# A change to a kernel

A Trainium2 kernel in raw Bass. Each change is traced through the code before it is run; then its result is given, and at the end why.

## The inputs

From the reference program:

~~~python
kernel_name = 'mk_adj_preln_d1_adj_r2_5dbf74'
_drawn_inputs = setup_inputs
def setup_inputs(seed: int=0):
    np.random.seed(seed)
    _w = jnp.asarray
    def _rec_inputs():
        import jax
        import jax.numpy as jnp
        _gk = jax.random.key(seed)
        x = 7.22e-05 + 1 * jax.random.normal(jax.random.fold_in(_gk, 1), (32, 256, 256), jnp.float32)
        _a = jax.random.bernoulli(jax.random.fold_in(_gk, 2), 0.0625, (256, 256))
        _a = jnp.logical_or(_a, jnp.swapaxes(_a, -1, -2))
        _a = jnp.logical_or(_a, jnp.eye(256, dtype=bool))
        _af = _a.astype(jnp.float32)
        _af = _af * jax.random.uniform(jax.random.fold_in(_gk, 3), (256, 256), jnp.float32, 0.05, 0.00390622)
        adj = _af
        return (x, adj)
    x, adj = _rec_inputs()
    def _L0_gnn_setup():
        import jax, jax.numpy as jnp
        import numpy as np
        B, N, D, T = (64, 128, 256, 3)
        def _lin(v, W, b):
            return jnp.einsum('...i,oi->...o', v, W) + b
        key = jax.random.key(seed)
        ks = jax.random.split(key, 12)
        s2 = 1.0 / np.sqrt(2 * D)
        s1 = 1.0 / np.sqrt(D)
        return {'x': jax.random.normal(ks[0], (B, N, D), jnp.float32), 'in_mat': jax.random.uniform(ks[1], (N, N), jnp.float32) / N, 'out_mat': jax.random.uniform(ks[2], (N, N), jnp.float32) / N, 'w3_w': jax.random.normal(ks[3], (D, 2 * D), jnp.float32) * s2, 'w3_b': jnp.zeros((D,), jnp.float32), 'u3_w': jax.random.normal(ks[4], (D, D), jnp.float32) * s1, 'u3_b': jnp.zeros((D,), jnp.float32), 'w4_w': jax.random.normal(ks[5], (D, 2 * D), jnp.float32) * s2, 'w4_b': jnp.zeros((D,), jnp.float32), 'w5_w': jax.random.normal(ks[6], (D, 2 * D), jnp.float32) * s2, 'w5_b': jnp.zeros((D,), jnp.float32), 'u5_w': jax.random.normal(ks[7], (D, D), jnp.float32) * s1, 'u5_b': jnp.zeros((D,), jnp.float32)}
    _L0_gnn_all = _L0_gnn_setup()
    _L0_gnn_in = {k: v for k, v in _L0_gnn_all.items() if k in ('w3_w', 'w3_b', 'u3_w', 'u3_b', 'w4_w', 'w4_b', 'w5_w', 'w5_b', 'u5_w', 'u5_b')}
    del _L0_gnn_all
    return {'x': x, 'adj': adj, 'L0_gnn_w3_w': _L0_gnn_in['w3_w'], 'L0_gnn_w3_b': _L0_gnn_in['w3_b'], 'L0_gnn_u3_w': _L0_gnn_in['u3_w'], 'L0_gnn_u3_b': _L0_gnn_in['u3_b'], 'L0_gnn_w4_w': _L0_gnn_in['w4_w'], 'L0_gnn_w4_b': _L0_gnn_in['w4_b'], 'L0_gnn_w5_w': _L0_gnn_in['w5_w'], 'L0_gnn_w5_b': _L0_gnn_in['w5_b'], 'L0_gnn_u5_w': _L0_gnn_in['u5_w'], 'L0_gnn_u5_b': _L0_gnn_in['u5_b']}
def setup_inputs(seed=0):
    import zlib
    import numpy as np
    out = dict(_drawn_inputs(seed))
    spreads = {'L0_gnn_w3_b': (0.0, 0.417),
     'L0_gnn_u3_b': (0.0, 0.345),
     'L0_gnn_w4_b': (0.0, 0.8),
     'L0_gnn_w5_b': (0.0, 0.1),
     'L0_gnn_u5_b': (0.0, 0.1)}
    factors = {}
    for name, (base, spread) in spreads.items():
        noise = np.random.default_rng([zlib.crc32(name.encode()), seed]).standard_normal(out[name].shape)
        drawn = base * np.exp(spread * noise) if base else spread * noise
        out[name] = jnp.asarray(drawn.astype(out[name].dtype))
    for name, factor in factors.items():
        out[name] = (out[name] * factor).astype(out[name].dtype)
    return out
~~~

## The kernel

This version passes the check below.

~~~python
from contextlib import ExitStack
import concourse.bass as bass
from concourse import mybir
F32 = mybir.dt.float32
F32R = mybir.dt.float32r
ALU = mybir.AluOpType
ACT = mybir.ActivationFunctionType
P = 128
EPS = 1e-5
STEPS = 3
STREAMS = 2
QD = 4
QP = 32
def gated_graph_network(nc, x, adj, w3_w, w3_b, u3_w, u3_b, w4_w, w4_b, w5_w, w5_b, u5_w, u5_b, out):
    B, N, D = x.shape
    KC = D // P
    NC = N // P
    GB = 2
    COLS = GB * N
    RC = GB * NC
    GROUPS = B // GB
    ROUNDS = GROUPS // STREAMS
    TPR = STEPS * STREAMS
    RUN = RC * KC * QP
    TURN = 16
    SPILL = 16 * QD
    assert KC == 2 and NC == 2 and COLS == 512 and GROUPS % STREAMS == 0 and STREAMS == 2 and RUN == 256
    x_groups = x.rearrange("(g b) (p c) d -> g p b c d", b=GB, p=P)
    out_groups = out.rearrange("(g b) (p c) d -> g p b c d", b=GB, p=P)
    h_scratch = nc.dram_tensor("h_scratch", [QD, QP, QD, RUN], F32).ap()
    h0_scratch = nc.dram_tensor("h0_scratch", [QD, QP, QD, RUN], F32).ap()
    with ExitStack() as ctx:
        def sb(name, shape, dt=F32):
            return ctx.enter_context(nc.sbuf_tensor(name, shape, dt))
        def sem(name):
            return ctx.enter_context(nc.semaphore(name))
        def per_stream(name, shape, dt=F32):
            return [sb(f"{name}{s}", shape, dt) for s in range(STREAMS)]
        MATS = ("adj", "u3", "u5", "w4", "w3", "w5")
        sources = {"adj": adj, "u3": u3_w, "w3": w3_w, "w4": w4_w, "w5": w5_w, "u5": u5_w}
        folded = ("w4", "w3", "w5")
        paired = ("adj", "u3", "u5")
        WARM_TURNS = 10
        SPARE_TURNS = 6
        rows = {m: sb(f"rows_{m}", [P, 2, sources[m].shape[1]]) for m in MATS}
        hi = {m: sb(f"{m}_hi", [P, 2, 256], F32R) for m in MATS}
        lo = {m: sb(f"{m}_lo", [P, 2, 256], F32R) for m in MATS}
        identity = sb("identity", [P, P])
        bias_cols = sb("bias_cols", [P, 5, KC])
        gate_bias = sb("gate_bias", [P, 4, KC])
        table_warm = sb("table_warm", [P, 1])
        eps_tile = sb("eps_tile", [P, RC])
        minus_half = sb("minus_half", [P, RC])
        minus_one = sb("minus_one", [P, RC])
        x_in = per_stream("x_in", [P, RC, D])
        x_out = per_stream("x_out", [P, RC, D])
        stats = per_stream("stats", [P, RC, 6])
        mean_var = per_stream("mean_var", [P, RC, 2])
        var_eps = per_stream("var_eps", [P, RC])
        inv_std = per_stream("inv_std", [P, RC])
        mean_scaled = per_stream("mean_scaled", [P, RC])
        shift = per_stream("shift", [P, RC])
        h0_rows = per_stream("h0_rows", [P, RC, D])
        h0_t = per_stream("h0_t", [P, QD, RUN])
        h0_blocks = sb("h0_blocks", [P, QD, RUN])
        h_blocks = sb("h_blocks", [P, QD, RUN])
        h_rows = sb("h_rows", [P, QD, RUN])
        nat_hi = per_stream("nat_hi", [P, RC, D], F32R)
        nat_lo = per_stream("nat_lo", [P, RC, D], F32R)
        h_t = per_stream("h_t", [P, KC, COLS])
        state_hi = per_stream("state_hi", [P, KC, COLS], F32R)
        state_lo = per_stream("state_lo", [P, KC, COLS], F32R)
        shared = sb("shared", [P, KC, COLS])
        z_gate = sb("z_gate", [P, KC, COLS])
        not_z = sb("not_z", [P, KC, COLS])
        kept_h = sb("kept_h", [P, KC, COLS])
        agg_hi = sb("agg_hi", [P, KC, COLS], F32R)
        agg_lo = sb("agg_lo", [P, KC, COLS], F32R)
        r_gate = sb("r_gate", [P, KC, COLS])
        rh_hi = sb("rh_hi", [P, KC, COLS], F32R)
        rh_lo = sb("rh_lo", [P, KC, COLS], F32R)
        cand = sb("cand", [P, KC, COLS])
        def bank_pair(name):
            return [ctx.enter_context(nc.psum_tensor(f"{name}{c}", [P, 512], F32)) for c in range(2)]
        agg_ps = bank_pair("agg_ps")
        z_ps = bank_pair("z_ps")
        r_ps = bank_pair("r_ps")
        cand_ps = bank_pair("cand_ps")
        mat_loaded = {m: sem(f"{m}_loaded") for m in MATS}
        bias_loaded = sem("bias_loaded")
        x_loaded = [sem(f"x_loaded{s}") for s in range(STREAMS)]
        first_x_loaded = [sem(f"first_x_loaded{b}") for b in range(GB)]
        residual_loaded = [sem(f"residual_loaded{s}") for s in range(STREAMS)]
        stored = [sem(f"stored{s}") for s in range(STREAMS)]
        consts_set = sem("consts_set")
        blank_set = sem("blank_set")
        identity_set = sem("identity_set")
        folded_sum = {m: sem(f"{m}_folded_sum") for m in folded}
        mat_turned = {m: sem(f"{m}_turned") for m in MATS}
        mat_hi_set = {m: sem(f"{m}_hi_set") for m in MATS}
        mat_lo_set = {m: sem(f"{m}_lo_set") for m in MATS}
        bias_set = sem("bias_set")
        first_stats_done = sem("first_stats_done")
        first_mean_var_done = sem("first_mean_var_done")
        first_var_eps_done = sem("first_var_eps_done")
        first_inv_std_done = sem("first_inv_std_done")
        first_scale_done = sem("first_scale_done")
        first_nat_hi_done = sem("first_nat_hi_done")
        centred_done = sem("centred_done")
        stats_done = sem("stats_done")
        mean_var_done = sem("mean_var_done")
        ln_chain = sem("ln_chain")
        ln_scale_done = sem("ln_scale_done")
        h0_done = sem("h0_done")
        h0_turned = sem("h0_turned")
        h0_t_saved = sem("h0_t_saved")
        h0_blocks_done = sem("h0_blocks_done")
        h0_landed = sem("h0_landed")
        out_done = sem("out_done")
        shared_mm = sem("shared_mm")
        agg_mm = sem("agg_mm")
        z_mm = sem("z_mm")
        r_mm = sem("r_mm")
        cand_mm = sem("cand_mm")
        turned_mm = sem("turned_mm")
        shared_saved = sem("shared_saved")
        agg_hi_done = sem("agg_hi_done")
        agg_lo_done = sem("agg_lo_done")
        z_done = sem("z_done")
        r_pre_done = sem("r_pre_done")
        r_done = sem("r_done")
        rh_done = sem("rh_done")
        rh_hi_done = sem("rh_hi_done")
        rh_lo_done = sem("rh_lo_done")
        cand_done = sem("cand_done")
        kept_done = sem("kept_done")
        z_cand_done = sem("z_cand_done")
        h_done = sem("h_done")
        h_blocks_done = sem("h_blocks_done")
        h_landed = sem("h_landed")
        h_spilled = sem("h_spilled")
        h0_spilled = sem("h0_spilled")
        state_hi_done = sem("state_hi_done")
        state_lo_done = sem("state_lo_done")
        nat_hi_done = sem("nat_hi_done")
        nat_lo_done = sem("nat_lo_done")
        def count(q, c):
            return 2 * q + (c + 1)
        def whole(q):
            return q + 1
        def run_slots(slot, engine):
            slot(1, 1, 0, False, True)
            with nc.Fori(0, ROUNDS - 1, engines=(engine.engine,), hint_back_edge=True) as i:
                for j in range(STREAMS, TPR + STREAMS):
                    slot(TPR * i + j, j, i, False, True)
            for j in range(STREAMS, TPR):
                slot(TPR * (ROUNDS - 1) + j, j, ROUNDS - 1, False, False)
        LAST = TPR * ROUNDS - 1
        def last_part(b, o):
            return KC * LAST + KC * b + o + 1
        def last_bank(b, o):
            return (cand_ps, r_ps)[b][o][:, 0:N]
        def last_turned(b, c):
            return (agg_ps, z_ps)[b][c]
        def place(j):
            return j % STREAMS, (j // STREAMS) % STEPS
        def prep_bank(m):
            return (*z_ps, *r_ps[::-1], *agg_ps)[MATS.index(m)]
        def by_quadrant(ap):
            return ap.rearrange("p (r m i) -> p r m i", r=RC, m=QD)
        def first_state(s, c):
            return h0_t[s][:].rearrange("p m (r k i) -> p k r m i", r=RC, k=KC)[:, c]
        def landed_rows(b):
            return h_rows[:].rearrange("p a (r f) -> p r a f", r=RC)[:, NC * b:NC * (b + 1)]
        def in_order(ap):
            return ap.rearrange("p r (a f) -> p r a f", a=QD)
        block = ctx.enter_context(nc.Block())
        @block.sync
        def _(sp):
            def load_x(g, s):
                sp.dma_start(x_in[s][:].rearrange("p (b c) d -> p b c d", b=GB),
                             x_groups[g]).then_inc(x_loaded[s], 16)
            def load_mat(m):
                sp.dma_start(rows[m][:], sources[m].rearrange("(p c) k -> p c k", c=2)).then_inc(mat_loaded[m], 16)
            for b in range(GB):
                sp.dma_start(x_in[0][:, NC * b:NC * (b + 1)], x_groups[0][:, b]).then_inc(first_x_loaded[b], 16)
            load_mat("w4")
            for s in range(STREAMS):
                sp.sem_inc(stored[s], 16)
            for semaphore, turns in ((h0_blocks_done, KC), (h0_spilled, SPILL), (h0_landed, TURN)):
                sp.sem_inc(semaphore, turns)
            load_mat("w3")
            load_x(1, 1)
            load_mat("w5")
            for n, b in enumerate((w3_b, u3_b, w4_b, w5_b, u5_b)):
                sp.dma_start(bias_cols[:, n], b.rearrange("(p c) -> p c", c=KC)).then_inc(bias_loaded, 16)
            def turn_rows(p):
                sp.wait_ge(h_blocks_done, count(p, KC - 1))
                for a in range(QD):
                    sp.dma_start(h_scratch[:, :, a].rearrange("m i e -> i m e"),
                                 h_blocks[QP * a:QP * (a + 1)]).then_inc(h_spilled, 16)
                sp.wait_ge(h_spilled, SPILL * (p + 1))
                sp.dma_start(h_rows[:].rearrange("p a e -> p (a e)"),
                             h_scratch.rearrange("m i a e -> (m i) (a e)")).then_inc(h_landed, 16)
            def turn_first(u, s):
                sp.wait_ge(h0_blocks_done, KC * u)
                for m in range(QD):
                    sp.dma_start(h0_scratch[:, :, m].rearrange("a i e -> i a e"),
                                 h0_blocks[QP * m:QP * (m + 1)]).then_inc(h0_spilled, 16)
                sp.wait_ge(h0_spilled, SPILL * u)
                sp.dma_start(h0_t[s][:].rearrange("p m e -> p (m e)"),
                             h0_scratch.rearrange("a i m e -> (a i) (m e)")).then_inc(h0_landed, 16)
            def refill(u, s):
                sp.wait_ge(h0_done, u - 1)
                sp.wait_ge(nat_hi_done, GB)
                load_x(u, s)
            def load_residual(u, s, i):
                sp.wait_ge(stored[s], 16 * i + 16)
                sp.dma_start(x_out[s][:].rearrange("p (b c) d -> p b c d", b=GB),
                             x_groups[u]).then_inc(residual_loaded[s], 16)
            def store(u, s):
                sp.wait_ge(out_done, 2 * u + 2)
                sp.dma_start(out_groups[u], x_out[s][:].rearrange("p (b c) d -> p b c d", b=GB)
                             ).then_inc(stored[s], 16)
            def slot(q, j, i, first, more):
                back, back_t = place(j - 1)
                last_step = back_t == STEPS - 1
                if j == 2 and more:
                    for s in range(STREAMS):
                        refill(STREAMS * i + (STREAMS + s), s)
                if j in (3, 4):
                    load_residual(STREAMS * i + (j - 3), j - 3, i)
                turn_rows(q - 1)
                if j in (4, 5) and more:
                    turn_first(STREAMS * i + (STREAMS + j - 4), j - 4)
                if last_step:
                    store(STREAMS * i + back, back)
            run_slots(slot, sp)
            sp.wait_ge(out_done, 2 * (GROUPS - 1) + NC)
            sp.dma_start(out_groups[GROUPS - 1][:, 0], x_out[1][:, 0:NC]).then_inc(stored[1], 16)
            sp.wait_ge(out_done, 2 * (GROUPS - 1) + NC + 1)
            sp.dma_start(out_groups[GROUPS - 1][:, 1, 0], x_out[1][:, NC]).then_inc(stored[1], 16)
            sp.wait_ge(stored[0], 16 * ROUNDS + 16)
            sp.wait_ge(stored[1], 16 * ROUNDS + 48)
        @block.gpsimd
        def _(pool):
            nc.gpsimd.memset(identity[:], 0.0).then_inc(consts_set, 1)
            nc.gpsimd.memset(eps_tile[:], EPS).then_inc(consts_set, 1)
            nc.gpsimd.memset(minus_half[:], -0.5).then_inc(consts_set, 1)
            nc.gpsimd.memset(minus_one[:], -1.0).then_inc(consts_set, 1)
            pool.wait_ge(consts_set, 4)
            nc.gpsimd.affine_select(out=identity[:], in_=identity[:], compare_op=ALU.not_equal, fill=1.0,
                                    base=0, pattern=[[-1, P]], channel_multiplier=1).then_inc(identity_set, 1)
            def fold(m):
                pool.wait_ge(mat_loaded[m], 16)
                nc.gpsimd.tensor_tensor(rows[m][:, :, 0:D], rows[m][:, :, 0:D], rows[m][:, :, D:2 * D],
                                        ALU.add).then_inc(folded_sum[m], 1)
            def sum_biases():
                pool.wait_ge(bias_loaded, 80)
                for gate, (a, b) in enumerate(((0, 1), (2, 1), (3, 4))):
                    nc.gpsimd.tensor_tensor(gate_bias[:, gate], bias_cols[:, a], bias_cols[:, b],
                                            ALU.add).then_inc(bias_set, 1)
                pool.wait_ge(bias_set, 3)
                nc.gpsimd.tensor_tensor(gate_bias[:, 3], gate_bias[:, 0], minus_one[:, 0:KC],
                                        ALU.mult).then_inc(bias_set, 1)
            def ln_scale(n, s):
                pool.wait_ge(mean_var_done, n + 1)
                nc.gpsimd.tensor_tensor(var_eps[s][:], mean_var[s][:, :, 1], eps_tile[:], ALU.add).then_inc(ln_chain, 1)
                pool.wait_ge(ln_chain, 3 * n + 1)
                nc.gpsimd.tensor_tensor(inv_std[s][:], var_eps[s][:], minus_half[:], ALU.pow).then_inc(ln_chain, 1)
                pool.wait_ge(ln_chain, 3 * n + 2)
                nc.gpsimd.tensor_tensor(mean_scaled[s][:], mean_var[s][:, :, 0], inv_std[s][:],
                                        ALU.mult).then_inc(ln_chain, 1)
                pool.wait_ge(ln_chain, 3 * n + 3)
                nc.gpsimd.tensor_tensor(shift[s][:], mean_scaled[s][:], minus_one[:],
                                        ALU.mult).then_inc(ln_scale_done, 1)
            def first_inv_std(n, s, part):
                pool.wait_ge(first_var_eps_done, n)
                span = slice(part[0], part[-1] + 1)
                nc.gpsimd.tensor_tensor(inv_std[s][:, span], var_eps[s][:, span], minus_half[:, span],
                                        ALU.pow).then_inc(first_inv_std_done, 1)
            def centre(n, s, part):
                pool.wait_ge(first_scale_done, n)
                for rc in part:
                    ins = nc.gpsimd.tensor_scalar(h0_rows[s][:, rc], x_in[s][:, rc], inv_std[s][:, rc:rc + 1],
                                                  shift[s][:, rc:rc + 1], ALU.mult, ALU.add)
                ins.then_inc(centred_done if n == 1 else h0_done, 1)
            for b in range(GB):
                half = range(NC * b, NC * (b + 1))
                first_inv_std(b + 1, 0, half)
                centre(b + 1, 0, half)
            pool.wait_ge(nat_lo_done, GB)
            fold("w3")
            fold("w5")
            sum_biases()
            first_inv_std(GB + 1, 1, range(RC))
            centre(GB + 1, 1, range(RC))
            with pool.Fori(0, ROUNDS - 1) as i:
                for s in range(STREAMS):
                    ln_scale(STREAMS * i + s, s)
        @block.scalar
        def _(act):
            act.dma_start(rows["adj"][:], adj.rearrange("(p c) k -> p c k", c=2)).then_inc(mat_loaded["adj"], 16)
            act.dma_start(rows["u3"][:], u3_w.rearrange("(p c) k -> p c k", c=2)).then_inc(mat_loaded["u3"], 16)
            act.dma_start(rows["u5"][:], u5_w.rearrange("(p c) k -> p c k", c=2)).then_inc(mat_loaded["u5"], 16)
            act.wait_ge(blank_set, 1)
            nc.scalar.activation(table_warm[:], table_warm[:], ACT.Sigmoid)
            def normalise(s):
                for rc in range(RC):
                    ins = nc.scalar.activation(h0_rows[s][:, rc], x_in[s][:, rc], ACT.Relu,
                                               bias=shift[s][:, rc:rc + 1], scale=inv_std[s][:, rc:rc + 1])
                ins.then_inc(h0_done, 1)
            def first_rows_hi(u, s):
                act.wait_ge(h0_done, u + 1)
                for b in range(GB):
                    part = slice(NC * b, NC * (b + 1))
                    nc.scalar.activation(nat_hi[s][:, part], h0_rows[s][:, part], ACT.Copy).then_inc(nat_hi_done, 1)
            def first_state_hi(s):
                for c in range(KC):
                    nc.scalar.activation(by_quadrant(state_hi[s][:, c]), first_state(s, c),
                                         ACT.Copy).then_inc(state_hi_done, 1)
            def update_cand(p):
                for c in range(KC):
                    act.wait_ge(cand_mm, count(p, c))
                    nc.scalar.activation(cand[:, c], cand_ps[c][:], ACT.Tanh,
                                         bias=gate_bias[:, 2, c:c + 1]).then_inc(cand_done, 1)
            def save_agg_hi(q):
                for c in range(KC):
                    act.wait_ge(agg_mm, count(q, c))
                    nc.scalar.activation(agg_hi[:, c], agg_ps[c][:], ACT.Copy).then_inc(agg_hi_done, 1)
            def save_shared(q, c):
                act.wait_ge(shared_mm, count(q, c))
                nc.scalar.activation(shared[:, c], z_ps[c][:], ACT.Copy).then_inc(shared_saved, 1)
            def reset_gate(q):
                for c in range(KC):
                    act.wait_ge(r_pre_done, count(q, c))
                    nc.scalar.activation(r_gate[:, c], r_gate[:, c], ACT.Sigmoid,
                                         bias=gate_bias[:, 1, c:c + 1]).then_inc(r_done, 1)
            def save_rh_hi(q):
                for c in range(KC):
                    act.wait_ge(rh_done, count(q, c))
                    nc.scalar.activation(rh_hi[:, c], r_gate[:, c], ACT.Copy).then_inc(rh_hi_done, 1)
            def z_sigmoids(q, c):
                act.wait_ge(z_mm, count(q, c))
                nc.scalar.activation(z_gate[:, c], z_ps[c][:], ACT.Sigmoid, bias=gate_bias[:, 0, c:c + 1])
                nc.scalar.activation(not_z[:, c], z_ps[c][:], ACT.Sigmoid, scale=-1.0,
                                     bias=gate_bias[:, 3, c:c + 1]).then_inc(z_done, 1)
            def slot(q, j, i, first, more):
                s, t = place(j)
                back, back_t = place(j - 1)
                last_step = back_t == STEPS - 1
                u_next = STREAMS * i + (STREAMS + back)
                update_cand(q - 1)
                if j == 1:
                    relu_first_state(1, r_ps)
                save_agg_hi(q)
                if not last_step:
                    for c in range(KC):
                        act.wait_ge(h_done, count(q - 1, c))
                        nc.scalar.activation(state_hi[back][:, c], h_t[back][:, c], ACT.Copy).then_inc(state_hi_done, 1)
                for c in range(KC):
                    save_shared(q, c)
                reset_gate(q)
                save_rh_hi(q)
                act.wait_ge(kept_done, count(q - 1, KC - 1))
                act.wait_ge(z_cand_done, count(q - 1, KC - 1))
                z_sigmoids(q, 0)
                if last_step and more:
                    first_rows_hi(u_next, back)
                if not last_step:
                    act.wait_ge(h_landed, TURN * q)
                    for b in range(GB):
                        nc.scalar.activation(in_order(nat_hi[back][:, NC * b:NC * (b + 1)]), landed_rows(b),
                                             ACT.Copy).then_inc(nat_hi_done, 1)
                z_sigmoids(q, 1)
                if last_step and more:
                    act.wait_ge(h0_landed, TURN * u_next)
                    first_state_hi(back)
                if more and j in (STEPS, STEPS + 1):
                    act.wait_ge(ln_scale_done, STREAMS * i + (1 + j - STEPS))
                    normalise(j - STEPS)
            def mat_hi(m):
                act.wait_ge(mat_turned[m], 1)
                nc.scalar.activation(hi[m][:].rearrange("p k o -> p (k o)"), prep_bank(m)[:],
                                     ACT.Copy).then_inc(mat_hi_set[m], 1)
            def first_nat_hi(b):
                act.wait_ge(first_scale_done, b + 1)
                for c in range(NC):
                    rc = NC * b + c
                    nc.scalar.activation(nat_hi[0][:, rc], x_in[0][:, rc], ACT.Relu, bias=shift[0][:, rc:rc + 1],
                                         scale=inv_std[0][:, rc:rc + 1]
                                         ).then_inc(nat_hi_done if c == NC - 1 else first_nat_hi_done, 1)
            def relu_state_hi(q, banks):
                for c in range(KC):
                    act.wait_ge(h0_turned, count(q, c))
                    nc.scalar.activation(state_hi[q][:, c], banks[c][:], ACT.Relu).then_inc(state_hi_done, 1)
            def relu_first_state(q, banks):
                for c in range(KC):
                    act.wait_ge(state_lo_done, count(q, c))
                    nc.scalar.activation(first_state(q, c), by_quadrant(banks[c][:]), ACT.Relu).then_inc(h0_t_saved, 1)
            mat_hi("adj")
            first_nat_hi(0)
            mat_hi("u3")
            first_nat_hi(1)
            mat_hi("u5")
            relu_state_hi(0, cand_ps)
            save_agg_hi(0)
            mat_hi("w4")
            save_shared(0, 0)
            mat_hi("w3")
            save_shared(0, 1)
            mat_hi("w5")
            relu_first_state(0, cand_ps)
            act.wait_ge(bias_set, 4)
            reset_gate(0)
            z_sigmoids(0, 0)
            save_rh_hi(0)
            act.wait_ge(h0_done, 2)
            for b in range(GB):
                part = slice(NC * b, NC * (b + 1))
                nc.scalar.activation(nat_hi[1][:, part], h0_rows[1][:, part], ACT.Relu).then_inc(nat_hi_done, 1)
            z_sigmoids(0, 1)
            relu_state_hi(1, r_ps)
            run_slots(slot, act)
            for b in range(GB):
                for o in range(KC):
                    cols_b = slice(N * b, N * (b + 1))
                    act.wait_ge(cand_mm, last_part(b, o))
                    nc.scalar.activation(cand[:, o, cols_b], last_bank(b, o), ACT.Tanh,
                                         bias=gate_bias[:, 2, o:o + 1]).then_inc(cand_done, 1)
            act.wait_ge(out_done, 2 * (GROUPS - 1) + KC * NC)
            act.dma_start(out_groups[GROUPS - 1][:, 1, 1], x_out[1][:, NC + 1]).then_inc(stored[1], 16)
        @block.vector
        def _(dve):
            nc.vector.memset(table_warm[:], 0.0).then_inc(blank_set, 1)
            def layernorm_stats(s, loads):
                dve.wait_ge(x_loaded[s], 16 * loads)
                for rc in range(RC):
                    ins = nc.vector.bn_stats(stats[s][:, rc], x_in[s][:, rc])
                ins.then_inc(stats_done, 1)
            def layernorm_mean_var(s):
                for rc in range(RC):
                    ins = nc.vector.bn_aggr(mean_var[s][:, rc], stats[s][:, rc])
                ins.then_inc(mean_var_done, 1)
            def first_blocks(u, s):
                dve.wait_ge(h0_done, u + 1)
                for k in range(KC):
                    nc.vector.transpose(h0_blocks[:].rearrange("p a (r k i) -> p k r a i", r=RC, k=KC)[:, k],
                                        h0_rows[s][:].rearrange("p r (a j k) -> p k r a j", a=QD, k=KC)[:, k]
                                        ).then_inc(h0_blocks_done, 1)
            def first_rows_lo(q, s):
                for b in range(GB):
                    dve.wait_ge(nat_hi_done, count(q, b))
                    part = slice(NC * b, NC * (b + 1))
                    nc.vector.tensor_tensor(nat_lo[s][:, part], h0_rows[s][:, part],
                                            nat_hi[s][:, part].bitcast(F32), ALU.subtract).then_inc(nat_lo_done, 1)
            def first_state_lo(q, s):
                for c in range(KC):
                    dve.wait_ge(state_hi_done, count(q, c))
                    nc.vector.tensor_tensor(by_quadrant(state_lo[s][:, c]), first_state(s, c),
                                            by_quadrant(state_hi[s][:, c].bitcast(F32)),
                                            ALU.subtract).then_inc(state_lo_done, 1)
            def update(p, s):
                for c in range(KC):
                    dve.wait_ge(cand_done, count(p, c))
                    nc.vector.tensor_tensor(cand[:, c], z_gate[:, c], cand[:, c], ALU.mult).then_inc(z_cand_done, 1)
                    dve.wait_ge(kept_done, count(p, c))
                    dve.wait_ge(z_cand_done, count(p, c))
                    nc.vector.tensor_tensor(h_t[s][:, c], kept_h[:, c], cand[:, c], ALU.add).then_inc(h_done, 1)
            def blocks_of_h(p, s):
                for c in range(KC):
                    dve.wait_ge(h_done, count(p, c))
                    nc.vector.transpose(h_blocks[:].rearrange("p m (r j k) -> p k r m j", r=RC, k=KC)[:, c],
                                        by_quadrant(h_t[s][:, c])).then_inc(h_blocks_done, 1)
            def save_agg_lo(q):
                for c in range(KC):
                    dve.wait_ge(agg_hi_done, count(q, c))
                    nc.vector.tensor_tensor(agg_lo[:, c], agg_ps[c][:], agg_hi[:, c].bitcast(F32),
                                            ALU.subtract).then_inc(agg_lo_done, 1)
            def r_sum(q, c):
                dve.wait_ge(r_mm, count(q, c))
                dve.wait_ge(shared_saved, count(q, c))
                nc.vector.tensor_tensor(r_gate[:, c], r_ps[c][:], shared[:, c], ALU.add).then_inc(r_pre_done, 1)
            def reset_state(q, old):
                for c in range(KC):
                    dve.wait_ge(r_done, count(q, c))
                    nc.vector.tensor_tensor(by_quadrant(r_gate[:, c]), by_quadrant(r_gate[:, c]), old(c),
                                            ALU.mult).then_inc(rh_done, 1)
            def save_rh_lo(q):
                dve.wait_ge(rh_hi_done, count(q, KC - 1))
                nc.vector.tensor_tensor(rh_lo[:], r_gate[:], rh_hi[:].bitcast(F32), ALU.subtract).then_inc(rh_lo_done, 1)
            def keep_state(q, old):
                for c in range(KC):
                    dve.wait_ge(z_done, count(q, c))
                    nc.vector.tensor_tensor(by_quadrant(kept_h[:, c]), by_quadrant(not_z[:, c]), old(c),
                                            ALU.mult).then_inc(kept_done, 1)
            def slot(q, j, i, first, more):
                s, t = place(j)
                back, back_t = place(j - 1)
                last_step = back_t == STEPS - 1
                update(q - 1, back)
                if j == 1:
                    save_agg_lo(q)
                blocks_of_h(q - 1, back)
                if j > 1:
                    save_agg_lo(q)
                if not last_step:
                    for c in range(KC):
                        dve.wait_ge(state_hi_done, count(q + 1, c))
                        nc.vector.tensor_tensor(state_lo[back][:, c], h_t[back][:, c],
                                                state_hi[back][:, c].bitcast(F32),
                                                ALU.subtract).then_inc(state_lo_done, 1)
                if j in (4, 5) and more:
                    dve.wait_ge(h0_landed, TURN * (STREAMS * i + (STREAMS + j - 5)))
                    first_blocks(STREAMS * i + (STREAMS + j - 4), j - 4)
                def old(c):
                    return first_state(s, c) if t == 0 else by_quadrant(h_t[s][:, c])
                for c in range(KC):
                    r_sum(q, c)
                reset_state(q, old)
                if j in (2, 3) and more:
                    layernorm_stats(j - 2, i + (2 if j == 3 else 1))
                    dve.wait_ge(stats_done, STREAMS * i + (j - 1))
                save_rh_lo(q)
                if j in (2, 3) and more:
                    layernorm_mean_var(j - 2)
                if last_step and more:
                    first_rows_lo(q + 1, back)
                if not last_step:
                    for b in range(GB):
                        dve.wait_ge(nat_hi_done, count(q + 1, b))
                        nc.vector.tensor_tensor(in_order(nat_lo[back][:, NC * b:NC * (b + 1)]), landed_rows(b),
                                                in_order(nat_hi[back][:, NC * b:NC * (b + 1)].bitcast(F32)),
                                                ALU.subtract).then_inc(nat_lo_done, 1)
                keep_state(q, old)
                if last_step and not first:
                    dve.wait_ge(residual_loaded[back], 16 * i + 16)
                    dve.wait_ge(h_landed, TURN * q)
                    for b in range(GB):
                        mine = in_order(x_out[back][:, NC * b:NC * (b + 1)])
                        nc.vector.tensor_tensor(mine, landed_rows(b), mine, ALU.add).then_inc(out_done, 1)
                if last_step and more:
                    first_state_lo(q + 1, back)
            def mat_lo(m):
                dve.wait_ge(mat_hi_set[m], 1)
                nc.vector.tensor_tensor(lo[m][:].rearrange("p k o -> p (k o)"), prep_bank(m)[:],
                                        hi[m][:].rearrange("p k o -> p (k o)").bitcast(F32),
                                        ALU.subtract).then_inc(mat_lo_set[m], 1)
            def first_stats(s, part):
                for rc in part:
                    nc.vector.bn_stats(stats[s][:, rc], x_in[s][:, rc]).then_inc(first_stats_done, 1)
            def first_var_eps(n, s, part):
                dve.wait_ge(first_stats_done, (NC, RC, 2 * RC)[n - 1])
                for rc in part:
                    ins = nc.vector.bn_aggr(mean_var[s][:, rc], stats[s][:, rc])
                ins.then_inc(first_mean_var_done, 1)
                dve.wait_ge(first_mean_var_done, n)
                span = slice(part[0], part[-1] + 1)
                nc.vector.tensor_scalar(var_eps[s][:, span], mean_var[s][:, span, 1], EPS, None,
                                        ALU.add).then_inc(first_var_eps_done, 1)
            def first_shift(n, s, part):
                dve.wait_ge(first_inv_std_done, n)
                span = slice(part[0], part[-1] + 1)
                nc.vector.scalar_tensor_tensor(shift[s][:, span], mean_var[s][:, span, 0], -1.0, inv_std[s][:, span],
                                               ALU.mult, ALU.mult).then_inc(first_scale_done, 1)
            def relu_nat_lo(q, b):
                if q == 0:
                    dve.wait_ge(centred_done if b == 0 else h0_done, 1)
                dve.wait_ge(nat_hi_done, count(q, b))
                part = slice(NC * b, NC * (b + 1))
                nc.vector.scalar_tensor_tensor(nat_lo[q][:, part], h0_rows[q][:, part], 0.0,
                                               nat_hi[q][:, part].bitcast(F32), ALU.max,
                                               ALU.subtract).then_inc(nat_lo_done, 1)
            def relu_state_lo(q, banks):
                for c in range(KC):
                    dve.wait_ge(state_hi_done, count(q, c))
                    nc.vector.scalar_tensor_tensor(state_lo[q][:, c], banks[c][:], 0.0, state_hi[q][:, c].bitcast(F32),
                                                   ALU.max, ALU.subtract).then_inc(state_lo_done, 1)
            halves = [range(NC * b, NC * (b + 1)) for b in range(GB)]
            dve.wait_ge(first_x_loaded[0], 16)
            first_stats(0, halves[0])
            first_var_eps(1, 0, halves[0])
            dve.wait_ge(first_x_loaded[1], 16)
            first_stats(0, halves[1][:1])
            first_shift(1, 0, halves[0])
            first_stats(0, halves[1][1:])
            first_var_eps(2, 0, halves[1])
            mat_lo("adj")
            relu_nat_lo(0, 0)
            first_shift(2, 0, halves[1])
            dve.wait_ge(mat_loaded["w4"], 16)
            nc.vector.tensor_tensor(rows["w4"][:, :, 0:D], rows["w4"][:, :, 0:D], rows["w4"][:, :, D:2 * D],
                                    ALU.add).then_inc(folded_sum["w4"], 1)
            mat_lo("u3")
            relu_nat_lo(0, 1)
            relu_state_lo(0, cand_ps)
            save_agg_lo(0)
            mat_lo("w4")
            mat_lo("u5")
            dve.wait_ge(x_loaded[1], 16)
            first_stats(1, range(RC))
            mat_lo("w3")
            first_var_eps(3, 1, range(RC))
            r_sum(0, 0)
            first_shift(3, 1, range(RC))
            r_sum(0, 1)
            mat_lo("w5")
            dve.wait_ge(h0_t_saved, KC)
            reset_state(0, lambda c: first_state(0, c))
            save_rh_lo(0)
            for b in range(GB):
                relu_nat_lo(1, b)
            keep_state(0, lambda c: first_state(0, c))
            relu_state_lo(1, r_ps)
            run_slots(slot, dve)
            dve.wait_ge(kept_done, count(LAST, KC - 1))
            dve.wait_ge(residual_loaded[1], 16 * ROUNDS)
            for b in range(GB):
                cols_b = slice(N * b, N * (b + 1))
                for o in range(KC):
                    dve.wait_ge(cand_done, last_part(b, o))
                    nc.vector.tensor_tensor(cand[:, o, cols_b], z_gate[:, o, cols_b], cand[:, o, cols_b],
                                            ALU.mult).then_inc(z_cand_done, 1)
                    dve.wait_ge(z_cand_done, last_part(b, o))
                    nc.vector.tensor_tensor(h_t[STREAMS - 1][:, o, cols_b], kept_h[:, o, cols_b], cand[:, o, cols_b],
                                            ALU.add).then_inc(h_done, 1)
            for b in range(GB):
                for c in range(NC):
                    dve.wait_ge(turned_mm, NC * b + c + 1)
                    mine = x_out[1][:, NC * b + c].rearrange("p (f k) -> p k f", k=KC)
                    turned = last_turned(b, c)[:, 0:D].rearrange("p (k f) -> p k f", k=KC)
                    nc.vector.tensor_tensor(mine, turned, mine, ALU.add).then_inc(out_done, 1)
        @block.tensor
        def _(pe):
            def product(bank, m, o, part_hi, part_lo, hi_ready, lo_ready, opens, closed):
                rows_o = slice(P * o, P * (o + 1))
                for k in range(KC):
                    hi_ready(k)
                    pe.matmul(bank[:], hi[m][:, k, rows_o], part_hi[:, k], start=opens and k == 0, stop=False,
                              skip_group_check=True)
                    pe.matmul(bank[:], lo[m][:, k, rows_o], part_hi[:, k], start=False, stop=False,
                              skip_group_check=True)
                for k in range(KC):
                    lo_ready(k)
                    mm = pe.matmul(bank[:], hi[m][:, k, rows_o], part_lo[:, k], start=False, stop=k == KC - 1,
                                   skip_group_check=True)
                if closed is not None:
                    mm.then_inc(closed, 1)
            def waits(signal, q, o):
                return lambda k: pe.wait_ge(signal, count(q, k)) if o == 0 else None
            def wait_whole(signal, q, o):
                return lambda k: pe.wait_ge(signal, whole(q)) if o == 0 and k == 0 else None
            def aggregate(q, s):
                for d in range(KC):
                    cols_d = slice(P * d, P * (d + 1))
                    for b in range(GB):
                        dst = agg_ps[d][:, N * b:N * (b + 1)]
                        if d == 0:
                            pe.wait_ge(nat_lo_done, count(q, b))
                        for c in range(NC):
                            rc = NC * b + c
                            pe.matmul(dst, nat_hi[s][:, rc, cols_d], hi["adj"][:, c], start=c == 0, stop=False)
                            pe.matmul(dst, nat_hi[s][:, rc, cols_d], lo["adj"][:, c], start=False, stop=False)
                        for c in range(NC):
                            rc = NC * b + c
                            mm = pe.matmul(dst, nat_lo[s][:, rc, cols_d], hi["adj"][:, c], start=False,
                                           stop=c == NC - 1)
                    mm.then_inc(agg_mm, 1)
            def close_cand(p):
                for o in range(KC):
                    product(cand_ps[o], "u5", o, rh_hi, rh_lo, waits(rh_hi_done, p, o), wait_whole(rh_lo_done, p, o),
                            False, cand_mm)
            def last_product(b, o, m, part_hi, part_lo, hi_ready, lo_ready, opens):
                rows_o, cols_b, bank = slice(P * o, P * (o + 1)), slice(N * b, N * (b + 1)), last_bank(b, o)
                for k in range(KC):
                    hi_ready(k)
                    pe.matmul(bank, hi[m][:, k, rows_o], part_hi[:, k, cols_b], start=opens and k == 0, stop=False,
                              skip_group_check=True)
                    pe.matmul(bank, lo[m][:, k, rows_o], part_hi[:, k, cols_b], start=False, stop=False,
                              skip_group_check=True)
                for k in range(KC):
                    lo_ready(k)
                    mm = pe.matmul(bank, hi[m][:, k, rows_o], part_lo[:, k, cols_b], start=False,
                                   stop=k == KC - 1, skip_group_check=True)
                if not opens:
                    mm.then_inc(cand_mm, 1)
            def open_last(q):
                for b in range(GB):
                    for o in range(KC):
                        if b == 0:
                            pe.wait_ge(cand_done, count(q - 1, o))
                        else:
                            pe.wait_ge(r_pre_done, count(q, o))
                        last_product(b, o, "w5", agg_hi, agg_lo, lambda k: None, lambda k: None, True)
            def close_last():
                for b in range(GB):
                    for o in range(KC):
                        once = b == 0 and o == 0
                        last_product(b, o, "u5", rh_hi, rh_lo,
                                     lambda k: pe.wait_ge(rh_hi_done, count(LAST, k)) if once else None,
                                     lambda k: pe.wait_ge(rh_lo_done, whole(LAST)) if once and k == 0 else None,
                                     False)
            def turn_last():
                for b in range(GB):
                    for o in range(KC):
                        pe.wait_ge(h_done, last_part(b, o))
                        for c in range(NC):
                            mm = pe.transpose(last_turned(b, c)[:, P * o:P * (o + 1)],
                                              h_t[STREAMS - 1][:, o, N * b + P * c:N * b + P * (c + 1)], identity[:])
                            if o == KC - 1:
                                mm.then_inc(turned_mm, 1)
            def state_product(q, s):
                for o in range(KC):
                    product(z_ps[o], "u3", o, state_hi[s], state_lo[s], waits(state_hi_done, q, o),
                            waits(state_lo_done, q, o), True, shared_mm)
            def reset_product(q, o):
                product(r_ps[o], "w4", o, agg_hi, agg_lo, waits(agg_hi_done, q, o), waits(agg_lo_done, q, o),
                        True, r_mm)
            def update_product(q, o):
                pe.wait_ge(shared_saved, count(q, o))
                product(z_ps[o], "w3", o, agg_hi, agg_lo, waits(agg_hi_done, q, o), waits(agg_lo_done, q, o),
                        False, z_mm)
            def open_cand(q, o):
                product(cand_ps[o], "w5", o, agg_hi, agg_lo, waits(agg_hi_done, q, o),
                        waits(agg_lo_done, q, o), True, None)
            def slot(q, j, i, first, more):
                s, t = place(j)
                close_cand(q - 1)
                aggregate(q, s)
                for o in range(KC):
                    pe.wait_ge(z_done, count(q - 1, o))
                state_product(q, s)
                if j == 1:
                    pe.wait_ge(h0_t_saved, 2 * KC)
                for o in range(KC):
                    pe.wait_ge(r_pre_done, count(q - 1, o))
                    reset_product(q, o)
                for o in range(KC):
                    update_product(q, o)
                if not more and j == TPR - 1:
                    open_last(q)
                    return
                for o in range(KC):
                    pe.wait_ge(cand_done, count(q - 1, o))
                    open_cand(q, o)
            def turn_mat(m):
                if m in folded:
                    pe.wait_ge(folded_sum[m], 1)
                else:
                    pe.wait_ge(mat_loaded[m], 16)
                for k in range(2):
                    for o in range(2):
                        if m in paired:
                            part = rows[m][:, o, 0:D].rearrange("p (f c) -> p c f", c=KC)[:, k]
                        else:
                            part = rows[m][:, o, P * k:P * (k + 1)]
                        at = 256 * k + P * o
                        mm = pe.transpose(prep_bank(m)[:, at:at + P], part, identity[:])
                mm.then_inc(mat_turned[m], 1)
            def first_aggregate_hi(b):
                cols_b = slice(N * b, N * (b + 1))
                for c in range(NC):
                    rc = NC * b + c
                    if c == 0:
                        pe.wait_ge(first_nat_hi_done, b + 1)
                    else:
                        pe.wait_ge(nat_hi_done, b + 1)
                    for d in range(KC):
                        pe.matmul(agg_ps[d][:, cols_b], nat_hi[0][:, rc, P * d:P * (d + 1)], hi["adj"][:, c],
                                  start=rc == 0, stop=False, skip_group_check=True)
                if b == 0:
                    pe.wait_ge(mat_lo_set["adj"], 1)
                for c in range(NC):
                    rc = NC * b + c
                    for d in range(KC):
                        pe.matmul(agg_ps[d][:, cols_b], nat_hi[0][:, rc, P * d:P * (d + 1)], lo["adj"][:, c],
                                  start=False, stop=False, skip_group_check=True)
            def first_aggregate_lo(b):
                pe.wait_ge(nat_lo_done, b + 1)
                for d in range(KC):
                    for c in range(NC):
                        mm = pe.matmul(agg_ps[d][:, N * b:N * (b + 1)], nat_lo[0][:, NC * b + c, P * d:P * (d + 1)],
                                       hi["adj"][:, c], start=False, stop=c == NC - 1, skip_group_check=True)
                    if b == GB - 1:
                        mm.then_inc(agg_mm, 1)
            def turn_first_rows(s, b, banks):
                for k in range(KC):
                    for rc in range(NC * b, NC * (b + 1)):
                        part = h0_rows[s][:, rc].rearrange("p (f c) -> p c f", c=KC)[:, k]
                        mm = pe.transpose(banks[k][:, P * rc:P * (rc + 1)], part, identity[:])
                    if b == GB - 1:
                        mm.then_inc(h0_turned, 1)
            def keep_warm(turns):
                for n in range(turns):
                    pe.transpose(agg_ps[1][:, 0:P], identity[:], identity[:])
            pe.wait_ge(identity_set, 1)
            keep_warm(WARM_TURNS)
            turn_mat("adj")
            turn_mat("u3")
            keep_warm(SPARE_TURNS)
            pe.wait_ge(first_scale_done, 1)
            turn_mat("u5")
            pe.wait_ge(mat_hi_set["adj"], 1)
            first_aggregate_hi(0)
            pe.wait_ge(centred_done, 1)
            turn_first_rows(0, 0, cand_ps)
            first_aggregate_lo(0)
            first_aggregate_hi(1)
            pe.wait_ge(h0_done, 1)
            turn_first_rows(0, 1, cand_ps)
            turn_mat("w4")
            first_aggregate_lo(1)
            pe.wait_ge(mat_lo_set["u3"], 1)
            state_product(0, 0)
            pe.wait_ge(agg_lo_done, 1)
            turn_mat("w3")
            pe.wait_ge(agg_lo_done, 2)
            turn_mat("w5")
            pe.wait_ge(mat_lo_set["w4"], 1)
            reset_product(0, 0)
            pe.wait_ge(mat_lo_set["u5"], 1)
            reset_product(0, 1)
            pe.wait_ge(mat_lo_set["w3"], 1)
            for o in range(KC):
                update_product(0, o)
            pe.wait_ge(mat_lo_set["w5"], 1)
            pe.wait_ge(h0_t_saved, KC)
            for o in range(KC):
                open_cand(0, o)
            pe.wait_ge(h0_done, 2)
            for c in range(KC):
                pe.wait_ge(r_pre_done, c + 1)
            for b in range(GB):
                turn_first_rows(1, b, r_ps)
            run_slots(slot, pe)
            close_last()
            turn_last()
_INS = ["x", "adj", "L0_gnn_w3_w", "L0_gnn_w3_b", "L0_gnn_u3_w", "L0_gnn_u3_b", "L0_gnn_w4_w", "L0_gnn_w4_b",
        "L0_gnn_w5_w", "L0_gnn_w5_b", "L0_gnn_u5_w", "L0_gnn_u5_b"]
def kernel(**inputs):
    import numpy as _np
    import concourse.bacc as _bacc
    from concourse import mybir as _mybir
    from concourse.bass_utils import run_bass_kernel_spmd as _run
    nc = _bacc.Bacc("TRN2", target_bir_lowering=False, num_devices=1)
    arrays, args = {}, []
    for name in _INS:
        a = _np.ascontiguousarray(inputs[name])
        arrays[f"in_{name}_dram"] = a
        args.append(nc.dram_tensor(f"in_{name}_dram", a.shape, _mybir.dt.from_np(a.dtype), kind="ExternalInput").ap())
    out = nc.dram_tensor("out_0_dram", inputs["x"].shape, _mybir.dt.float32, kind="ExternalOutput").ap()
    gated_graph_network(nc, *args, out)
    r = _run(nc, [arrays], core_ids=[0])
    return r.results[0]["out_0_dram"]
~~~

## The check

Each version is built for the chip and then run in the instruction-level simulator with its race detector on. The run must end, and the outputs must be finite and agree with the reference within bounds. A version can fail by a data race, a semaphore race, a deadlock, NaN or inf, wrong values, a read of memory that it has not written, or a refusal by the build. The simulator fills memory that was never written with NaN and refuses most reads of bytes that still belong to an earlier tile.

## Change 1, to the kernel above

~~~diff
--- before.py
+++ after.py
@@ -40,8 +40,7 @@
         sources = {"adj": adj, "u3": u3_w, "w3": w3_w, "w4": w4_w, "w5": w5_w, "u5": u5_w}
         folded = ("w4", "w3", "w5")
         paired = ("adj", "u3", "u5")
-        WARM_TURNS = 10
-        SPARE_TURNS = 6
+        WARM_TURNS = 12
         rows = {m: sb(f"rows_{m}", [P, 2, sources[m].shape[1]]) for m in MATS}
         hi = {m: sb(f"{m}_hi", [P, 2, 256], F32R) for m in MATS}
         lo = {m: sb(f"{m}_lo", [P, 2, 256], F32R) for m in MATS}
@@ -49,6 +48,7 @@
         bias_cols = sb("bias_cols", [P, 5, KC])
         gate_bias = sb("gate_bias", [P, 4, KC])
         table_warm = sb("table_warm", [P, 1])
+        filler = sb("filler", [P, 2 * P], F32R)
         eps_tile = sb("eps_tile", [P, RC])
         minus_half = sb("minus_half", [P, RC])
         minus_one = sb("minus_one", [P, RC])
@@ -94,6 +94,7 @@
         stored = [sem(f"stored{s}") for s in range(STREAMS)]
         consts_set = sem("consts_set")
         blank_set = sem("blank_set")
+        filler_set = sem("filler_set")
         identity_set = sem("identity_set")
         folded_sum = {m: sem(f"{m}_folded_sum") for m in folded}
         mat_turned = {m: sem(f"{m}_turned") for m in MATS}
@@ -432,6 +433,7 @@
             act.dma_start(out_groups[GROUPS - 1][:, 1, 1], x_out[1][:, NC + 1]).then_inc(stored[1], 16)
         @block.vector
         def _(dve):
+            nc.vector.memset(filler[:].bitcast(F32), 0.5).then_inc(filler_set, 1)
             nc.vector.memset(table_warm[:], 0.0).then_inc(blank_set, 1)
             def layernorm_stats(s, loads):
                 dve.wait_ge(x_loaded[s], 16 * loads)
@@ -792,13 +794,20 @@
                         mm.then_inc(h0_turned, 1)
             def keep_warm(turns):
                 for n in range(turns):
-                    pe.transpose(agg_ps[1][:, 0:P], identity[:], identity[:])
+                    pe.matmul(agg_ps[1][:, 0:2 * P], filler[:, 0:P], filler[:], start=True, stop=True)
+            pe.wait_ge(filler_set, 1)
+            keep_warm(WARM_TURNS)
+            pe.wait_ge(first_x_loaded[0], 16)
             pe.wait_ge(identity_set, 1)
-            keep_warm(WARM_TURNS)
+            keep_warm(1)
             turn_mat("adj")
+            pe.wait_ge(first_stats_done, NC)
+            keep_warm(1)
+            pe.wait_ge(first_var_eps_done, 1)
+            keep_warm(2)
             turn_mat("u3")
-            keep_warm(SPARE_TURNS)
             pe.wait_ge(first_scale_done, 1)
+            keep_warm(1)
             turn_mat("u5")
             pe.wait_ge(mat_hi_set["adj"], 1)
             first_aggregate_hi(0)
~~~

### Trace

1. The diff, hunk by hunk.
 - `WARM_TURNS` goes from 10 to 12; `SPARE_TURNS` is removed.
 - A new SBUF tensor `filler`, [P, 256] F32R, 1 KiB per partition.
 - A new semaphore `filler_set`.
 - The vector queue gains a first instruction, a memset of `filler[:].bitcast(F32)` to 0.5, incrementing `filler_set`.
 - `keep_warm` issues matmuls of `filler` into `agg_ps[1][:, 0:256]` instead of transposes of `identity` into `[:, 0:P]`.
 - The tensor prologue waits on `filler_set`, `first_x_loaded[0]`, `first_stats_done` and `first_var_eps_done`, with fillers placed between the turns.

2. Removed name. `SPARE_TURNS` was used only in `keep_warm(SPARE_TURNS)`, and that line is gone. `WARM_TURNS` is still used once. No name is left dangling.

3. Space in SBUF. In bytes per partition for the large tensors:
 - `rows`: adj, u3 and u5 take 2*256*4 = 2048 each, 6144; w3, w4 and w5 take 4096 each, 12288; together 18432.
 - `hi` and `lo`: 12 * 2048 = 24576. Running total 43008.
 - `identity` 512; running total 43520.
 - `x_in`, `x_out`, `h0_rows`, `h0_t`, `nat_hi`, `nat_lo`, `h_t`, `state_hi`, `state_lo`: 9 pairs at 4096 each, 73728. Running total 117248.
 - `h0_blocks`, `h_blocks`, `h_rows`: 12288. Running total 129536.
 - `shared`, `z_gate`, `not_z`, `kept_h`, `agg_hi`, `agg_lo`, `r_gate`, `rh_hi`, `rh_lo`, `cand`: 40960. Running total 170496.
 - The small tensors stay below 1 KiB. Adding 1024 gives about 172.5 KB, or 168.5 KiB, against the roughly 208 KiB usable that the Trainium skill's SBUF page states. Space is no issue.

4. Semaphore count, since one is added against 256.
 - Loads and stores: 6 + 1 + 2 + 2 + 2 + 2 = 15.
 - `consts_set`, `blank_set`, `filler_set`, `identity_set` 4; folded 3; turned, hi and lo 18; `bias_set` 1: total 41.
 - The remaining single names from `first_stats_done` to `nat_lo_done` number about 50. The total is near 91, well inside 256 even with reserved ones.

5. Legality of the filler operands.
 - `filler[:, 0:P]` is the stationary operand, 128 by 128 F32R; `filler[:]` is the moving operand, 128 by 256. The output is 128 by 256 fp32, 1 KiB in one bank, `agg_ps[1]`, and the shapes agree.
 - Both operands have one dtype, as the passing products do with `hi[m]` and `part_hi`.
 - Could the builder demand that an F32R operand be written as F32R by its producer? Every other F32R tensor is written by an activation or tensor_tensor with an F32R output; the filler is written through `.bitcast(F32)`. This is the first F32R matmul operand whose producer writes F32. The printed code has no such bitcast on a written operand, and no rule for such a check is printed. The value 0.5 is exact in any reduced fp32 format, so no value question arises. The possible refusal stays a residual risk.
 - The memset on the vector engine is a plain fp32 write to SBUF, 4-byte aligned.

6. Who writes `filler` before the matmuls read it? The memset covers all 256 columns on 128 partitions and increments `filler_set` to 1 on completion. `pe.wait_ge(filler_set, 1)` precedes the first `keep_warm`. No later write touches `filler`, so all 17 matmuls read settled bytes. Nothing is NaN: each result is 128 * 0.25 = 32.

7. PSUM bank `agg_ps[1]` in the prologue. `prep_bank` maps adj to `z_ps[0]`, u3 to `z_ps[1]`, w4 to `r_ps[1]`, w3 to `r_ps[0]`, u5 by index. MATS is ("adj","u3","u5","w4","w3","w5") and the tuple is (z0, z1, r1, r0, agg0, agg1): so u5 is `r_ps[1]`, w4 `r_ps[0]`, w3 `agg_ps[0]` and w5 `agg_ps[1]`. This corrects the w4 and w3 banks just named.
 - The w5 turn comes much later, after `agg_lo_done` reaches 2. The last filler precedes `turn_mat("u5")`. No other engine reads `agg_ps[1]` before `agg_mm` is 1, so no cross-engine access meets a filler.

8. Does filler data leak into the aggregate? `first_aggregate_hi(0)` writes `agg_ps[1][:, 0:256]` with `start=rc == 0` at rc = 0. The start clears the bits over the bank and overwrites columns 0 to 255. For b = 1, rc = 2 has `start=False` and writes columns 256 to 511. The fillers set bits only on columns 0 to 255, and the later start clears the whole bank in any case, as the Trainium skill's PSUM page gives the zero region. So rc = 2 finds clear bits and overwrites. The result is independent of the fillers. Each filler has `start=True, stop=True`, so no group is left open. The PSUM page also says matmuls start and complete in program order, which orders filler against aggregate on the same bank.

9. New waits, tested for cycles.
 - `first_x_loaded[0]` >= 16: the first sync DMA, unconditional; one increment of 16, and wait value 16 is its full count. It is also waited on by the vector queue; two waiters are harmless because nothing clears it.
 - `identity_set` needs four Pool memsets and the affine_select, which wait on nothing outside Pool.
 - `first_stats_done` >= NC = 2: `first_stats(0, halves[0])` gives 1, 2 on the vector queue after its x wait. It needs nothing from the tensor queue.
 - `first_var_eps_done` >= 1: the vector queue waits `first_stats_done` 2 and `first_mean_var_done` 1, then increments. It precedes `mat_lo("adj")`, the first vector instruction that depends on the tensor queue.
 - `first_scale_done` >= 1: `first_shift(1, ...)` needs `first_inv_std_done` 1 from Pool and `first_x_loaded[1]`, all before `mat_lo("adj")`. No cycle.

10. Could a wait be met by different increments? `first_stats_done` is incremented only by the vector queue in order, up to 8. The value 2 always means rc 0 and 1. The tensor queue uses it only as pacing and reads nothing through it. `first_var_eps_done` likewise has one source. No clears exist.

11. Removed ordering. Previously `identity_set` was waited on first; now it is still waited on before `turn_mat("adj")`, the first reader of `identity`. `turn_mat("adj")` keeps its own wait on `mat_loaded["adj"]`, and u3 and u5 theirs. The vector queue's added neighbour: the `table_warm` memset follows the filler memset and shares no bytes; ScalarE still waits on `blank_set`.

12. Forecast. No race, cycle or leaked value follows from the lines. The riskiest new access is the F32R filler operand written through an F32 view; for its data it is closed by `pe.wait_ge(filler_set, 1)`, and for the bank by `start=rc == 0`. The only open point is a builder rule on F32R producers, unprinted. A pass is expected.

Verdict before the run: it passes the check (chance of passing: 85 in 100).

### Result

The version passed the check. It also gave the right result on a Trainium2 chip.

## Why change 1 passed

A near version was refused by the build:

~~~text
AssertionError: memset: ap has dtype dt.float32r, which MEMSET cannot write (the compiler back end fails NEFF generation with NCC_IXCG864, an ISA check); memset a float32 bitcast of the access pattern instead, ap.bitcast(dt.float32), which fills it with the constant's float32 bits (a float32r matmul truncates the low 12 mantissa bits of whatever the tile holds)
  line 861, in kernel: gated_graph_network(nc, *args, out)
  line 434, in gated_graph_network: @block.vector
  line 436, in _: nc.vector.memset(filler[:], 0.5).then_inc(filler_set, 1)
~~~

From that version to this one:

~~~diff
--- before.py
+++ after.py
@@ -434,5 +434,5 @@
         @block.vector
         def _(dve):
-            nc.vector.memset(filler[:], 0.5).then_inc(filler_set, 1)
+            nc.vector.memset(filler[:].bitcast(F32), 0.5).then_inc(filler_set, 1)
             nc.vector.memset(table_warm[:], 0.0).then_inc(blank_set, 1)
             def layernorm_stats(s, loads):
~~~

The likeliest break is the new operand's dtype at its writer. `filler = sb("filler", [P, 2 * P], F32R)` is float32r because both matmul operands read it, but a MEMSET cannot write float32r. The line `nc.vector.memset(filler[:].bitcast(F32), 0.5)` keeps it legal by writing the same bytes through a float32 view. The near version differs only there, with `nc.vector.memset(filler[:], 0.5)`, and the build refused that line. The deciding rule comes from the message, which names `ap.bitcast(dt.float32)` as the accepted form. The message also says a float32r matmul truncates the low 12 mantissa bits, and 0.5 has none set.

The remaining risks close in the code. `pe.wait_ge(filler_set, 1)` puts the whole fill before the first of 12 + 1 + 1 + 2 + 1 = 17 filler matmuls. They touch only `agg_ps[1]`, columns 0 to 255. `first_aggregate_hi(0)` later writes those columns with `start=rc == 0`, and the Trainium skill's PSUM page says such a matmul clears the bank's bits and overwrites its outputs. The new pacing waits all count increments made before `mat_lo("adj")`, the first vector work that needs TensorE, so no cycle forms.

The trace in hindsight. The forecast was right. Steps 6 to 9 carried it; step 5 found the riskiest place but left its rule a guess ("stays a residual risk").

Step 4 is false: "number about 50" should be 44, so "near 91" should be 41 + 44 = 85. Step 5 is false: "Every other F32R tensor is written by an activation or tensor_tensor"; `relu_nat_lo` and `relu_state_lo` write `nat_lo` and `state_lo` with `scalar_tensor_tensor`. Step 7 first gave wrong banks for w4 and w3 and corrected them itself.

The pass and the correct chip run settle the doubt for this float32r operand, filled by a memset through a float32 view.

To carry over. When a change adds a float32r tile for matmul and fills it with memset, check that the memset writes a float32 bitcast of it, and that a completion wait and a later `start` matmul separate the filler from real results in the same bank.
